# A change to a kernel

A Trainium2 kernel in raw Bass. Each change is traced through the code before it is run; then its result is given, and at the end why.

## The inputs

From the reference program:

~~~python
kernel_name = 'mk_sandwich_d1_jaxref_r4_043234'
_drawn_inputs = setup_inputs
def setup_inputs(seed: int=0):
    np.random.seed(seed)
    _w = jnp.asarray
    def _L0_attn_setup():
        import jax, jax.numpy as jnp
        import numpy as np
        D_MODEL = 256
        N_HEADS = 32
        HEAD_DIM = D_MODEL // N_HEADS
        EPS = 1e-05
        key = jax.random.key(seed)
        ks = jax.random.split(key, 6)
        B, S = (2, 512)
        scale = 1.0 / np.sqrt(D_MODEL)
        return {'x': jax.random.normal(ks[0], (B, S, D_MODEL), dtype=jnp.float32), 'Wqkv_w': jax.random.normal(ks[1], (3 * D_MODEL, D_MODEL), dtype=jnp.float32) * scale, 'Wqkv_b': jax.random.normal(ks[2], (3 * D_MODEL,), dtype=jnp.float32) * 0.01, 'gn_w': jnp.ones((D_MODEL,), dtype=jnp.float32), 'gn_b': jnp.zeros((D_MODEL,), dtype=jnp.float32), 'out_w': jax.random.normal(ks[3], (D_MODEL, D_MODEL), dtype=jnp.float32) * scale, 'out_b': jax.random.normal(ks[4], (D_MODEL,), dtype=jnp.float32) * 0.01}
    _L0_attn_in = _L0_attn_setup()
    def _L0_ffn_setup():
        import jax, jax.numpy as jnp
        import numpy as np
        TOP_K = 2
        def _ffn(x, gw, uw, dw):
            return jax.nn.silu(x @ gw.T) * (x @ uw.T) @ dw.T
        key = jax.random.key(seed)
        ks = jax.random.split(key, 8)
        w = lambda k, shape: jax.random.normal(k, shape, jnp.float32) * 0.02
        return dict(x=jax.random.normal(ks[0], (4, 512, 256), jnp.float32), gate_w=w(ks[1], (8, 256)), expert_gate=w(ks[2], (8, 704, 256)), expert_up=w(ks[3], (8, 704, 256)), expert_down=w(ks[4], (8, 256, 704)), shared_gate=w(ks[5], (704, 256)), shared_up=w(ks[6], (704, 256)), shared_down=w(ks[7], (256, 704)))
    _L0_ffn_in = _L0_ffn_setup()
    _d = {'L0_attn_x': _L0_attn_in['x'], 'L0_attn_Wqkv_w': _L0_attn_in['Wqkv_w'], 'L0_attn_Wqkv_b': _L0_attn_in['Wqkv_b'], 'L0_attn_gn_w': _L0_attn_in['gn_w'], 'L0_attn_gn_b': _L0_attn_in['gn_b'], 'L0_attn_out_w': _L0_attn_in['out_w'], 'L0_attn_out_b': _L0_attn_in['out_b'], 'L0_ffn_gate_w': _L0_ffn_in['gate_w'], 'L0_ffn_expert_gate': _L0_ffn_in['expert_gate'], 'L0_ffn_expert_up': _L0_ffn_in['expert_up'], 'L0_ffn_expert_down': _L0_ffn_in['expert_down'], 'L0_ffn_shared_gate': _L0_ffn_in['shared_gate'], 'L0_ffn_shared_up': _L0_ffn_in['shared_up'], 'L0_ffn_shared_down': _L0_ffn_in['shared_down']}
    _x0 = _d['L0_attn_x']
    _d['L0_attn_x'] = jax.random.normal(jax.random.fold_in(jax.random.key(seed), 1), (8, 512, 256), dtype=_x0.dtype)
    del _x0
    return _d
def setup_inputs(seed=0):
    import zlib
    import numpy as np
    out = dict(_drawn_inputs(seed))
    spreads = {'L0_attn_gn_w': (1.0, 0.2), 'L0_attn_gn_b': (0.0, 0.1)}
    factors = {}
    for name, (base, spread) in spreads.items():
        noise = np.random.default_rng([zlib.crc32(name.encode()), seed]).standard_normal(out[name].shape)
        drawn = base * np.exp(spread * noise) if base else spread * noise
        out[name] = jnp.asarray(drawn.astype(out[name].dtype))
    for name, factor in factors.items():
        out[name] = (out[name] * factor).astype(out[name].dtype)
    return out
~~~

## The kernel

This version passes the check below. Parts that the changes do not touch are left out, as marked.

~~~python
from contextlib import ExitStack
import concourse.bass as bass
from concourse import mybir
F32 = mybir.dt.float32
F16 = mybir.dt.float16
I32 = mybir.dt.int32
BF16 = mybir.dt.bfloat16
ALU = mybir.AluOpType
ACT = mybir.ActivationFunctionType
AX = mybir.AxisListType
P = 128
B, S, D = 8, 512, 256
HD = 8
TOK = B * S
NT = S // P
KD = D // P
E = 8
F = 704
FC = 6
GU = 2 * F
GJ = GU // P
TW = 256
TT = TW // P
NTILE = 2 * TOK // TW + E - 1
NCOL = NTILE * TT
NTB = TOK // P
EPS = 1e-5
X_SCALE = 2.0 ** 11
SLOT_GU = 2 * KD * GU
SLOT_DN = FC * 2 * D
NSLOT = E + 1
NPRE = 7
# ... lines 33 to 40 left out
START = [(-1, "busy", 12), (-1, "ln1_stats"), (-1, "busy", 4), (-1, "ln1_apply"), (-1, "turn1"), (-1, "busy", 14), (-1, "turn1_out"), (-1, "q"), (-1, "q_out"), (-1, "kv", 0),
# ... lines 42 to 47 left out
         (0, "state"), (0, "xhl"), (0, "state_out"), (0, "rows2"), (0, "logits"), (0, "prep", 3), (0, "logits_out")]
PE_FIRST, PE_SECOND = tuple(range(B)), (0, B - 1)
def turned_before(b, by_pe):
    n = sum(c < b for c in by_pe)
# ... lines 52 to 54 left out
PART = tuple((NT * lo, NT * hi) for lo, hi in PART_B)
LAST_ORDER = [("ctx",), ("G", 0), ("ctx_out",), ("G", 1), ("channel_stats",), ("H", 0), ("group_mean",), ("H", 1), ("G", 2), ("group_var",),
# ... lines 57 to 76 stand in the diff
DONE = [min(GROUP * b + 11, NTILE) for b in range(B)]
CTX, GMEAN, GVAR, OUT, TURN1, QU, TURN2, STATE, LOGIT = 0, 2, 3, 4, 6, 8, 14, 16, 17
# ... lines 79 to 81 left out
USES_FIRST = [TURN1, TURN1 + 1, QU, QU + 1] + KV_USES + [STATE]
# ... lines 83 to 90 left out
def build(nc, x_in, gu_in, dn_in, wqkv_in, wout_in, cols_in, out):
    xf = x_in.rearrange("b s d -> (b s) d")
    of = out.rearrange("b s d -> (b s) d")
    with ExitStack() as ctx:
        def sb(name, cols, dt=F32, parts=P):
            return ctx.enter_context(nc.sbuf_tensor(name, [parts, cols], dt))
        def sem(name):
            return ctx.enter_context(nc.semaphore(name))
# ... lines 99 to 102 left out
        wdn = sb("wdn", NSLOT * SLOT_DN, F16)
        att = sb("att", 5120)
# ... lines 105 to 110 left out
        xhl = sb("xhl", 2 * KD * S, F16)
# ... lines 112 to 114 left out
        rows2 = spare[:, 2 * KD * S:2 * KD * S + 2 * NT * D].rearrange("p (t h d) -> p t h d", t=NT, h=2)
        attw = sb("attw", 2816)
# ... lines 117 to 123 left out
        bias16 = attw[:, 2520:2523].bitcast(BF16)
        pick_f = wgu[:, 2 * SLOT_GU:].bitcast(F32)[:, 0:NB * P].rearrange("p (n m) -> p n m", n=NB)
        silu = sb("silu", 2 * TW)
        hf = sb("hf", 2 * TW)
        hT = sb("hT", (FC * 2 - 1) * TW, F16)
        ysb = sb("ysb", TT * D)
        ident = sb("ident", P)
        mask = sb("mask", P)
        upper = sb("upper", P)
        ones = sb("ones", P)
        iota16 = sb("iota16", P, F16)
        ones16 = sb("ones16", P, BF16)
        diag = sb("diag", 2 * P, BF16)
        iota_i = silu[:, 0:P].bitcast(I32)
        rev = sb("rev", E)
        state = sb("state", KD * P)
        logits = sb("logits", NTB * E)
        colg = sb("colg", KD * E + 16)
        gateT, colv = colg[:, 0:KD * E], colg[:, KD * E:]
        sc = sb("sc", NSLOT * 4)
        early = wgu[:, SLOT_GU:].bitcast(F32)[:, 0:KD * 3 * D].rearrange("p (k c) -> p k c", k=KD)
        LN1, GN, LNO, LN2 = range(4)
        st6a, mva, vea, rstda = (sb(f"{name}", 4 * NT * w) for name, w in (("st6", 6), ("mv", 2), ("ve", 1), ("rstd", 1)))
        st6, mv, ve, rstd = ([arr[:, NT * w * n:NT * w * (n + 1)] for n in range(4)] for arr, w in ((st6a, 6), (mva, 2), (vea, 1), (rstda, 1)))
        nmr = sb("nmr", NT)
        mhalf = sb("mhalf", NT)
        gst = sb("gst", 16)
        mx = sb("mx", 4)
        mxa = sb("mxa", 4)
        pw = sb("pw", 8)
        small = sb("small", 200)
        tokf = sb("tokf", NTB)
        posi = sb("posi", 2 * NTB, I32)
        wts = sb("wts", 2 * NTB)
        lohi_i = sb("lohi_i", 2 * NTB, I32)
        idx = sb("idx", NCOL, I32)
        gate16 = idx[:, 0:KD * E].bitcast(F16)
        idxc = gst[:, 0:8].bitcast(I32)
        yw = sb("yw", 4)
        eid = sb("eid", NTILE, I32)
        row_i = sb("row_i", 2)
        stg_gu, stg_dn = wgu[:, E * SLOT_GU:].bitcast(F32), wdn[:, E * SLOT_DN:].bitcast(F32)
        last_gu, last_dn = att[:, 0:KD * GU], att[:, KD * GU:KD * GU + FC * D]
# ... lines 167 to 177 left out
        OHB = NT
# ... lines 179 to 185 left out
        col16 = state[:, NTB:NTB + NTILE].bitcast(F16)
# ... lines 187 to 190 left out
        picked = upper[:, 0:NCOL]
# ... lines 192 to 197 left out
        ps = [ctx.enter_context(nc.psum_tensor(f"ps{i}", [P, 512], F32)) for i in range(8)]
        gu_ps, y_ps, att_ps, max_ps = ps[0:2], ps[2:4], ps[3:7], ps[7]
        const_made = sem("const_made")
# ... lines 201 to 203 left out
        wqkv_staged = sem("wqkv_staged")
        setup_link = sem("setup_link")
# ... lines 206 to 215 left out
        stage_loaded = sem("stage_loaded")
# ... lines 217 to 232 left out
        gate_loaded = sem("gate_loaded")
# ... lines 234 to 246 left out
        rows2_made = sem("rows2_made")
        x2_turned = sem("x2_turned")
        xhl_made = sem("xhl_made")
        hi_x_made = sem("hi_x_made")
        logits_made = sem("logits_made")
        mx_made = sem("mx_made")
        diag_half = sem("diag_half")
        diag_made = sem("diag_made")
        max_spread = sem("max_spread")
        max_read = sem("max_read")
        scale_made = sem("scale_made")
        prep_hi = sem("prep_hi")
        prep_lo = sem("prep_lo")
# ... lines 260 to 274 left out
        eid_made = sem("eid_made")
# ... lines 276 to 293 left out
        order_made = sem("order_made")
        order_spread = sem("order_spread")
        last_loaded = sem("last_loaded")
# ... lines 297 to 307 left out
        def wait(eng, s, value):
            if not (isinstance(value, int) and value <= 0):
                eng.wait_ge(s, value)
        def slot_gu(slot, h, k, j, n=1):
            return wgu[:, bass.ds(slot * SLOT_GU + ((h * KD + k) * GJ + j) * P, n * P)]
        def slot_dn(slot, c, h):
            return wdn[:, bass.ds(slot * SLOT_DN + (h * FC + c) * D, D)]
        def piece_of(slot, h, n):
            if n < KD:
                at = slot * SLOT_GU + (h * KD + n) * GU
                return wgu[:, at:at + GU]
            at = slot * SLOT_DN + (h * FC + (n - KD) * FC // 2) * D
            return wdn[:, at:at + FC // 2 * D]
        def staged(gu, dn, n):
            return gu[:, n * GU:(n + 1) * GU] if n < KD else dn[:, (n - KD) * FC // 2 * D:(n - KD + 1) * FC // 2 * D]
# ... lines 323 to 335 left out
        def passed(eng):
            eng.sem_inc(wait_passed, 1)
# ... lines 338 to 349 left out
        def bank_ready(pe, b, n):
# ... lines 351 to 355 left out
            if m in (TURN1, TURN1 + 1):
                done = turned_before(rnd + 1, PE_FIRST)[0]
            elif m in (TURN2, TURN2 + 1):
                done = turned_before(rnd, PE_SECOND)[0]
            else:
                done = rnd + 1 if m in USES_FIRST else rnd
            pe.wait_ge(s, done * per + count)
        def use_done(eng, b, n):
            eng.wait_ge(att_done, BANK_USES.index((b, n)) + 1)
        NG = 4
        block = ctx.enter_context(nc.Block())
        @block.sync
        def _(sp):
# ... lines 369 to 371 left out
            sp.dma_start(colg[:, 0:KD * E + 12], cols_in).then_inc(gate_loaded, 16)
            sp.dma_start(early, wqkv_in.rearrange("p (k c) -> p k c", k=KD)).then_inc(wqkv_staged, 16)
            sp.dma_start(attw[:, 1536:2048], wout_in).then_inc(setup_loaded, 16)
            def load_stage(s, gu, dn):
                sp.dma_start(gu, gu_in[s]).then_inc(stage_loaded, 16)
                sp.dma_start(dn, dn_in[s]).then_inc(stage_loaded, 16)
            def stage_slot(s):
                sp.wait_ge(prep_lo, s * NG)
# ... lines 380 to 386 left out
            def turn2(b):
# ... lines 388 to 390 left out
                for t in range(NT):
                    sp.dma_start_transpose(xhl_v[b % 2].rearrange("p h k s -> p (h k) s")[:, :, t * P:(t + 1) * P],
                                           rows2[:, t].rearrange("p h d -> p (h d)")).then_inc(x2_turned, 16)
# ... lines 394 to 486 left out
        def _(pool):
# ... lines 488 to 504 left out
            g.affine_select(out=m3, in_=m3, compare_op=ALU.is_ge, fill=0.0, base=HD - 1,
                            pattern=[[HD, P // HD], [0, HD]], channel_multiplier=-1).then_inc(const_made, 1)
            g.tensor_copy(iota16[:, :], iota_i).then_inc(const_made, 1)
# ... lines 508 to 511 left out
            g.tensor_copy(tokf[:, :], lohi_i[:, 0:NTB]).then_inc(const_made, 1)
            g.tensor_copy(rev[:, :], posi[:, 0:E]).then_inc(const_made, 1)
            g.tensor_copy(row_i[:, 0:1], lohi_i[:, 0:1]).then_inc(const_made, 1)
            def route_constants():
                g.tensor_copy(expert_at, posi[:, E:2 * E]).then_inc(const_made, 1)
                pool.wait_ge(const_made, 2)
                g.tensor_copy(upper16, upper[:, :]).then_inc(const_made, 1)
# ... lines 519 to 547 left out
            def gather_x(i, r, first):
# ... lines 549 to 552 left out
                g.tensor_copy(idxc[:, 2 * r:2 * r + 2], idx[:, bass.ds(i * TT, TT)]).then_inc(idxc_made, 1)
# ... lines 554 to 558 left out
            def scatter(i):
                pool.wait_ge(y_made, (2 * B + i + 3) * TT)
                wait(pool, scattered, 16 * TT * i)
                g.tensor_copy(idxc[:, 4:6], idx_s[:, bass.ds(i * TT, TT)]).then_inc(idxs_made, 1)
# ... lines 563 to 587 left out
            for i in range(NTILE - 3, NTILE):
                scatter(i)
                if i == NTILE - 3:
# ... lines 591 to 595 left out
        def _(act):
            a = nc.scalar
            act.sem_inc(y_made, 2 * TT)
            act.sem_inc(y_stored, 16)
            act.wait_ge(wqkv_staged, 16)
            act.wait_ge(wscale_made, 1)
            def weight_hi(lo, hi):
                a.activation(wqkvT[:, 0, :, lo:hi], early[:, :, lo:hi], ACT.Copy, scale=colv[:, 12:13]).then_inc(w_hi_made, 1)
            weight_hi(0, D)
            def gate_up(t, c, slot):
# ... lines 606 to 625 left out
            def y_out(t, u, slot, routed=None):
# ... lines 627 to 629 left out
                else:
                    wait(act, scattered, 16 * TT * routed)
# ... lines 632 to 637 left out
            def ffn_step(kind, n, t0, slot):
                t, c = t0 + n // FC, n % FC
                if kind == "H":
                    gate_up(t, c, slot)
                    if n > 0:
                        hidden_hi(t0 + (n - 1) // FC, (n - 1) % FC)
                    if n == 2 * FC - 1:
                        hidden_hi(t, c)
                elif kind == "D" and c == FC - 1:
                    y_out(t, 0, slot)
            def prep(s, n, gu, dn):
                act.wait_ge(scale_made, s + 1)
                if s == NPRE and n == KD:
                    act.wait_ge(comb_stored, 16 * len(PART))
                wait(act, prep_lo, s * NG)
                a.activation(piece_of(s, 0, n), staged(gu, dn, n), ACT.Copy, scale=pw[:, 4 + n // KD:5 + n // KD]).then_inc(prep_hi, 1)
            def route_probs(n):
                act.wait_ge(diff_made, n + 1)
                a.activation(part_of(r_p, n), part_of(r_t, n), ACT.Exp).then_inc(exp_made, 1)
            for b, step in PROGRAM:
# ... lines 658 to 662 left out
                if kind == "turn1" and b + 1 not in PE_FIRST:
                    m = turned_before(b + 1, PE_FIRST)[1]
                    act.wait_ge(xn_made, b + 2)
                    wait(act, x1_turned, 16 * NT * m)
# ... lines 667 to 678 left out
                if kind == "kv_out":
                    t = step[1]
                    use_done(act, b, KV_USES[t])
                    if t >= 2:
                        wait(act, x2_made, b + 1)
                    a.activation(kv[:, t, :], att_bank(KV_USES[t])[:, :], ACT.Copy, scale=colv[:, 13:14]).then_inc(kv_made, 1)
                if kind == "ctx_out":
                    for m in range(KD):
                        use_done(act, b, CTX + m)
                        a.copy(qT[:, m, :], att_bank(CTX + m)[:, :]).then_inc(ctx_made, 1)
                if kind == "prep":
                    prep(b, step[1], stg_gu, stg_dn)
                if kind == "lno_apply":
                    act.wait_ge(nmr_made, b + 1)
                    for t in range(NT):
                        a.activation(orow[:, t, :], att_bank(OUT + t // 2)[:, t % 2 * D:(t % 2 + 1) * D], ACT.Identity, bias=nmr[:, t:t + 1], scale=rstd[LNO][:, t:t + 1]).then_inc(o_scaled, 1)
                if kind == "xhl" and b in PE_SECOND:
                    wait(act, gu_done, 2 * FC * (b - 1))
# ... lines 697 to 699 left out
                if kind == "rows2":
                    act.wait_ge(xn2_made, b + 1)
                    wait(act, x2_turned, 16 * NT * turned_before(b, PE_SECOND)[1])
                    wait(act, xn2_stored, 16 * b)
                    a.activation(rows2[:, :, 0, :], xres, ACT.Copy, scale=X_SCALE).then_inc(rows2_hi, 1)
# ... lines 705 to 710 left out
                if kind == "logits_out":
                    use_done(act, b, LOGIT)
                    a.activation(logits[:, bass.ds(b * NT * E, NT * E)], att_bank(LOGIT)[:, 0:NT * E], ACT.Copy, scale=colv[:, 15:16]).then_inc(logits_made, 1)
            for step in TAIL:
                if step[0] in "GDH":
                    ffn_step(step[0], step[1], 2 * B - 2, 0)
            def lay_out(i, c):
                kind, s, n = LATE.get((i, c), ("", 0, 0)) if isinstance(i, int) else ("", 0, 0)
                if kind == "prep":
                    prep(s, n, *((stg_gu, stg_dn) if s < E else (last_gu, last_dn)))
            def mid(b, n, c):
                if b is not None and n == 2 and c >= 2:
                    if c == 2:
                        act.wait_ge(cmb_nmr, b + 1)
                        passed(act)
# ... lines 726 to 744 left out
            def expert_of(i):
                if isinstance(i, int) and i == E:
                    act.wait_ge(eid_made, 1)
# ... lines 748 to 768 left out
        def _(pe):
            te = nc.tensor
            pe.sem_inc(dn_done, FC)
            pe.wait_ge(const_made, 7)
# ... lines 773 to 784 left out
            def down(t, u, c, slot, tiles_out=2):
                q = t * FC + c
                if c == 0:
                    pe.wait_ge(y_made, (t + tiles_out) * TT)
                pe.wait_ge(lo_made, q + 3)
                for tt in range(TT):
                    def h(hl):
                        at = (c * 2 + hl) * TW + tt * P
                        return hT[:, at:at + P]
                    pairs = ((0, 0), (0, 1), (1, 0)) if c < FC - 1 else ((0, 0), (0, 1))
                    for n, (hh, hw) in enumerate(pairs):
                        ins = te.matmul(y_bank(u, tt), h(hh), slot_dn(slot, c, hw), start=(c == 0 and n == 0 and tt == 0),
                                        stop=(c == FC - 1 and n == 1 and tt == TT - 1))
                ins.then_inc(dn_done, 1)
            def ffn_step(kind, n, t0, b):
                t, c = t0 + n // FC, n % FC
                if kind == "G":
                    u = n // FC
                    if t == 0 and c == 0:
                        pe.wait_ge(prep_lo, NG)
                    gate_up(t, c, 0, lambda h, k: xhl_v[t // 2 % 2][:, h, k, u * TW:(u + 1) * TW], *x2_count(t // 2))
                elif kind == "D":
                    down(t, 0, c, 0)
            def spread(s):
                pe.wait_ge(diag_made, s + 2)
                wait(pe, max_read, s + 1)
                wait(pe, rank_read, ranks_taken[0])
                spreads[0] += 1
                te.matmul(max_ps[:, 0:2 * P], ones16[:, :], diag[:, :], start=True, stop=True).then_inc(max_spread, 1)
            def each(a, n):
                return a.rearrange("p (o e) -> p o e", o=1).to_broadcast([P, n, E])
            def ranks(n):
                t0, t1 = PART[n]
                pe.wait_ge(const_made, 9)
                pe.wait_ge(m_made, n + 1)
                pe.wait_ge(max_read, spreads[0])
                dst = rank_bank(n)
                te.matmul(dst, upper16, m16[:, E * t0:E * t1], start=True, stop=False)
                for b in range(PART_B[n][0]):
                    te.matmul(dst.rearrange("p (t e) -> p t e", e=E), ones16[:, :], each(bsum16[:, E * b:E * b + E], t1 - t0), start=False, stop=False)
# ... lines 825 to 829 left out
            def invert(n, g):
# ... lines 831 to 851 left out
            for b, step in PROGRAM:
# ... lines 853 to 861 left out
                if kind == "kv" and b < 0 and step[1] == 0:
                    pe.wait_ge(bias_split, 1)
                    te.transpose(max_ps[0:3 * NB, 2 * P:3 * P], bias3, ident[:, :]).then_inc(bias_turned, 1)
# ... lines 865 to 877 left out
                if kind == "kv":
# ... lines 879 to 884 left out
                    te.matmul(att_bank(KV_USES[t])[:, :], ones16[:, :], bias_blocks[:, 0:4 * P], start=False, stop=True).then_inc(att_done, 1)
# ... lines 886 to 893 left out
                if kind == "ctx":
                    pe.wait_ge(state_made, b + 1)
                    pe.wait_ge(q_made, KD * (b + 1))
                    for m in range(KD):
                        bank_ready(pe, b, CTX + m)
                        te.matmul(att_bank(CTX + m)[:, :], state[:, m * P:(m + 1) * P], qT[:, m, :], start=True, stop=True).then_inc(att_done, 1)
                if kind == "group_mean":
                    pe.wait_ge(gstat_made, 2 * b + 1)
                    bank_ready(pe, b, GMEAN)
                    te.matmul(att_bank(GMEAN)[:, 0:4], mask[:, :], gst[:, 0:4], start=True, stop=True).then_inc(att_done, 1)
                if kind == "group_var":
                    pe.wait_ge(gstat_made, 2 * b + 2)
                    bank_ready(pe, b, GVAR)
                    te.matmul(att_bank(GVAR)[:, 0:2], mask[:, :], gst[:, 8:10], start=True, stop=True).then_inc(att_done, 1)
# ... lines 908 to 932 left out
            for step in TAIL:
# ... lines 934 to 936 left out
                if kind == "route_slots":
                    ranks(step[1])
                if kind == "route_counts":
                    pe.wait_ge(logits_made, B)
                    for b in range(B):
# ... lines 942 to 950 stand in the diff
                t = 2 * B + i
                def gu(c):
                    kind, s, n = LATE.get((i, c), ("", 0, 0)) if isinstance(i, int) else ("", 0, 0)
                    if c == 0 and isinstance(i, int) and i < E:
                        pe.wait_ge(prep_lo, NG * (max(i + 1, NPRE - 1) + 1))
# ... lines 956 to 961 stand in the diff
                if before is not None:
                    down(t - 1, 1 - r, 3, before)
                gu(1)
                if before is not None:
                    down(t - 1, 1 - r, 4, before)
                gu(2)
# ... lines 968 to 977 left out
            def expert_of(i):
                if isinstance(i, int) and i == E:
                    pe.wait_ge(eid_made, 1)
# ... lines 981 to 998 left out
            for i in range(NTILE - 3, NTILE):
                last = i == NTILE - 1
                s0, s1 = s1, routed(i, i % 2, s1, s0, later=None if last else lambda: expert_of(i + 1))
            for c in (3, 4, 5):
                down(2 * B + NTILE - 1, 0, c, s0)
        @block.vector
        def _(dve):
            v = nc.vector
            dve.sem_inc(h_made, 2)
            dve.sem_inc(lo_made, 2)
            def weight_max():
                dve.wait_ge(wqkv_staged, 16)
                v.tensor_reduce(mx[:, 0:1], early, AX.XY, ALU.max, apply_absolute_value=True).then_inc(setup_link, 1)
                dve.wait_ge(gate_loaded, 16)
                v.tensor_reduce(mx[:, 1:2], gateT, AX.X, ALU.max, apply_absolute_value=True).then_inc(setup_link, 1)
                dve.wait_ge(const_made, 7)
                dve.wait_ge(setup_link, 2)
                v.tensor_scalar(diag[:, 0:P], ident[:, :], mx[:, 0:1], None, ALU.mult)
                v.tensor_scalar(diag[:, P:2 * P], ident[:, :], mx[:, 1:2], None, ALU.mult).then_inc(diag_made, 1)
            def weight_scale():
                dve.wait_ge(max_spread, 1)
                v.tensor_reduce(mxa[:, 0:2], max_ps[:, 0:2 * P].rearrange("p (a n) -> p a n", a=2), AX.X, ALU.max).then_inc(max_read, 1)
                dve.wait_ge(max_read, 1)
                v.tensor_scalar(pw[:, 0:2], mxa[:, 0:2], 2.0 ** -30, None, ALU.max).then_inc(setup_link, 1)
                dve.wait_ge(setup_link, 3)
                v.tensor_scalar(pw[:, 2:4].bitcast(I32), pw[:, 0:2].bitcast(I32), 0x7F800000, None, ALU.bitwise_and).then_inc(setup_link, 1)
                dve.wait_ge(setup_link, 4)
                v.reciprocal(pw[:, 0:2], pw[:, 2:4]).then_inc(setup_link, 1)
                dve.wait_ge(setup_link, 5)
                v.tensor_scalar(colv[:, 14:15], pw[:, 1:2], 2.0 ** 14, None, ALU.mult)
                v.tensor_scalar(colv[:, 15:16], pw[:, 3:4], 2.0 ** -14 / X_SCALE, None, ALU.mult)
                v.tensor_scalar(colv[:, 12:13], pw[:, 0:1], 2.0 ** 14, None, ALU.mult)
                v.tensor_scalar(colv[:, 13:14], pw[:, 2:3], 2.0 ** -14 / X_SCALE, None, ALU.mult).then_inc(wscale_made, 1)
                dve.wait_ge(wscale_made, 1)
            def split_bias():
# ... lines 1034 to 1059 left out
            def gate_halves():
                v.tensor_scalar(gate16[:, 0:KD * E], gateT, colv[:, 14:15], None, ALU.mult).then_inc(gate_made, 1)
# ... lines 1062 to 1100 left out
            def ffn_step(kind, n, t0, slot):
                if kind == "H":
                    gate_up(t0 + n // FC, n % FC, slot)
                    if n > 0:
                        hidden_lo(t0 + (n - 1) // FC, (n - 1) % FC)
                    if n == 2 * FC - 1:
                        hidden_lo(t0 + n // FC, n % FC)
            def prep_max(s, n, gu, dn):
                if s < E:
                    dve.wait_ge(stage_loaded, 32 * (s + 1))
                else:
                    dve.wait_ge(last_loaded, 32)
                part = staged(gu, dn, n) if n < KD else dn
                v.tensor_reduce(mx[:, n:n + 1], part, AX.X, ALU.max, apply_absolute_value=True).then_inc(mx_made, 1)
            def prep_diag(s):
                dve.wait_ge(mx_made, 3 * s + 3)
                dve.wait_ge(max_spread, s + 1)
                v.tensor_scalar(diag[:, 0:P], ident[:, :], mx[:, 0:1], None, ALU.mult).then_inc(diag_half, 1)
                v.tensor_scalar(diag[:, P:2 * P], ident[:, :], mx[:, 2:3], None, ALU.mult)
                dve.wait_ge(diag_half, s + 1)
                v.scalar_tensor_tensor(out=diag[:, 0:P], in0=ident[:, :], scalar=mx[:, 1:2], in1=diag[:, 0:P], op0=ALU.mult, op1=ALU.max).then_inc(diag_made, 1)
            def prep_scale(s, l2):
                dve.wait_ge(max_spread, s + 2)
                wait(dve, prep_lo, s * NG)
                v.tensor_reduce(mxa[:, 0:2], max_ps[:, 0:2 * P].rearrange("p (a n) -> p a n", a=2), AX.X, ALU.max).then_inc(max_read, 1)
                dve.wait_ge(max_read, s + 2)
                l2(v.tensor_scalar(pw[:, 0:2], mxa[:, 0:2], 2.0 ** -30, None, ALU.max))
                l2(v.tensor_scalar(pw[:, 2:4].bitcast(I32), pw[:, 0:2].bitcast(I32), 0x7F800000, None, ALU.bitwise_and))
                l2(v.reciprocal(pw[:, 0:2], pw[:, 2:4]))
                v.tensor_scalar(pw[:, 4:6], pw[:, 0:2], 2.0 ** 14, None, ALU.mult)
                v.tensor_scalar(scale_of(s, 0), pw[:, 2:3], 2.0 ** -14 / X_SCALE, None, ALU.mult)
                v.tensor_scalar(scale_of(s, 1), pw[:, 0:1], 2.0 ** -17 / X_SCALE, None, ALU.mult)
                l2(v.scalar_tensor_tensor(out=pw[:, 6:7], in0=pw[:, 2:3], scalar=pw[:, 2:3], in1=pw[:, 3:4], op0=ALU.mult, op1=ALU.mult))
                v.tensor_scalar(scale_of(s, 2), pw[:, 6:7], 2.0 ** -11, None, ALU.mult).then_inc(scale_made, 1)
            def prep(s, n, gu, dn):
                dve.wait_ge(prep_hi, s * NG + n + 1)
                v.scalar_tensor_tensor(out=piece_of(s, 1, n), in0=staged(gu, dn, n), scalar=pw[:, 4 + n // KD:5 + n // KD], in1=piece_of(s, 0, n),
                                       op0=ALU.mult, op1=ALU.subtract).then_inc(prep_lo, 1)
            rlinks = [0]
            def rl(ins):
                ins.then_inc(rt_link, 1)
                rlinks[0] += 1
                dve.wait_ge(rt_link, rlinks[0])
# ... lines 1144 to 1148 left out
            def route(kind, n):
# ... lines 1150 to 1172 left out
                if kind == "route_top2":
# ... lines 1174 to 1177 left out
                    with nc.allow_low_precision(reason="whole numbers up to 4"):
                        v.tensor_reduce(sums.rearrange("p (b e) -> p b e", e=E), mm.rearrange("p (b t e) -> p b e t", t=NT, e=E), AX.X, ALU.add).then_inc(m_made, 1)
# ... lines 1180 to 1190 left out
                if kind == "route_positions":
                    if n == 0:
                        v.tensor_scalar(tokf[:, 0:NTB // 2], tokf[:, 0:NTB // 2], -float(TOK // 2), None, ALU.add)
                        rl(v.tensor_scalar(tokf[:, NTB // 2:], tokf[:, NTB // 2:], 1.0 - TOK // 2, None, ALU.add))
                        dve.wait_ge(const_made, 9)
                        rl(v.tensor_copy(tok16, tokf[:, :]))
                    dve.wait_ge(ranked, n + 1)
                    at = expert_at.rearrange("p (o e) -> p o e", o=1).to_broadcast([P, count, E])
                    v.tensor_tensor(te8(xx), te8(rank_bank(n)), at, ALU.add).then_inc(rank_read, 1)
# ... lines 1200 to 1211 left out
            def one_hi(dst, lo, hi, c0, c1, made):
                shape = [P, 2, hi - lo, c1 - c0]
# ... lines 1214 to 1218 left out
            def one_lo(g):
                shape = [P, 2, OHB, P]
# ... lines 1221 to 1223 left out
            def route_indices(n):
# ... lines 1225 to 1237 left out
                v.scalar_tensor_tensor(out=idx[:, lo:hi], in0=empty, scalar=-float(TOK // 2), in1=nums, op0=ALU.mult, op1=ALU.add).then_inc(idx_made, 1)
# ... lines 1239 to 1244 left out
            for b, step in PROGRAM:
                kind = step[0]
                if kind in "GDH":
                    ffn_step(kind, step[1], 2 * b - 2, 0)
                if kind == "ln1_stats":
                    dve.wait_ge(x_loaded, 16 * (b + 2))
                    stats(lambda t: xn[:, t, :], b, LN1)
                    if b < 0:
                        weight_max()
                if kind == "ln1_apply":
                    dve.wait_ge(rstd_made[LN1], b + 2)
                    normalise(xn, LN1).then_inc(xn_made, 1)
                    if b < 0:
                        weight_scale()
# ... lines 1259 to 1273 left out
                        ins = v.tensor_tensor(state[:, m * P:(m + 1) * P], att_bank(STATE)[:, m * P:(m + 1) * P], mask[:, :], ALU.mult)
                    ins.then_inc(state_made, 1)
                if kind.startswith("route"):
                    route(kind, step[1])
                if kind == "prep_max":
                    prep_max(b, step[1], stg_gu, stg_dn)
                    if b == 0 and step[1] == 0:
                        spread_bias()
                        gate_halves()
                if kind == "prep_diag":
                    prep_diag(b)
                if kind == "prep_scale":
                    prep_scale(b, lambda ins: linked(ins))
                if kind == "prep":
                    prep(b, step[1], stg_gu, stg_dn)
                if kind == "channel_stats":
# ... lines 1290 to 1325 left out
                if kind == "x2":
                    dve.wait_ge(o_scaled, NT * (b + 1))
                    dve.wait_ge(xres_loaded, 16 * (b + 1))
                    v.tensor_tensor(att[:, 0:1024], att[:, 0:1024], att[:, 2048:3072], ALU.add).then_inc(x2_made, 1)
# ... lines 1330 to 1340 left out
                if kind == "rows2":
                    dve.wait_ge(rows2_hi, b + 1)
                    v.scalar_tensor_tensor(out=rows2[:, :, 1, :], in0=xres, scalar=X_SCALE, in1=rows2[:, :, 0, :], op0=ALU.mult, op1=ALU.subtract).then_inc(rows2_made, 1)
            for step in TAIL:
# ... lines 1345 to 1354 left out
                if kind == "one_hi":
                    if step[1] == 0:
                        c3 = col16.rearrange("p (i h) -> p i h", h=TT)
# ... lines 1358 to 1370 left out
                if kind == "route_order":
# ... lines 1372 to 1380 left out
                    rl(v.tensor_reduce(order[:, 1:2], seg_oh, AX.X, ALU.add))
# ... lines 1382 to 1384 left out
                    rl(v.tensor_reduce(order[:, 2:4], s2, AX.X, ALU.add))
                    v.tensor_tensor(order[:, 4:5], order[:, 2:3], row_i[:, 1:2], ALU.add)
# ... lines 1387 to 1399 stand in the diff
                late_links[0] += 1
                dve.wait_ge(late_link, late_links[0])
            def lay_out(i, c):
                kind, s, n = LATE.get((i, c), ("", 0, 0)) if isinstance(i, int) else ("", 0, 0)
                stage = (stg_gu, stg_dn) if s < E else (last_gu, last_dn)
                if kind == "max":
                    prep_max(s, n, *stage)
                if kind == "diag":
                    prep_diag(s)
                if kind == "scale":
# ... lines 1410 to 1415 stand in the diff
                if kind == "indices":
                    route_indices(1)
# ... lines 1418 to 1421 left out
            def row_stats(rows, at, lo, hi):
# ... lines 1423 to 1429 left out
            def row_var(at, n):
                v.tensor_scalar(ve[at][:, 0:n], mv[at].rearrange("p (t s) -> p t s", s=2)[:, 0:n, 1], EPS, None, ALU.add).then_inc(cmb_ve, 1)
            def row_shift(at, n):
                v.scalar_tensor_tensor(out=cmb_shift[at][:, 0:n], in0=mv[at].rearrange("p (t s) -> p t s", s=2)[:, 0:n, 0], scalar=-1.0,
                                       in1=rstd[at][:, 0:n], op0=ALU.mult, op1=ALU.mult).then_inc(cmb_nmr, 1)
            def mid(b, n, c):
# ... lines 1436 to 1450 left out
                if n == 3 and c in (1, 3):
# ... lines 1452 to 1456 left out
                    at = slice(c - 1, c + 1)
# ... lines 1458 to 1460 left out
            def routed(i, r, slot, before, b=None, n=0):
                t = 2 * B + i
                gate_up(t, 0, slot)
                dve.wait_ge(y_made, (t + 1) * TT)
# ... lines 1465 to 1504 left out
            for h in range(2):
                at = slice(2 * h, 2 * h + 2)
                dve.wait_ge(end_norm, h + 1)
                v.tensor_tensor(x2_end[:, at], x2_end[:, at], y_end[:, at], ALU.add).then_inc(end_made, 1)
def _laid_out(inputs):
# ... lines 1510 to 1524 left out
    gu = [gate_up(f32("L0_ffn_shared_gate"), f32("L0_ffn_shared_up"))] + [gate_up(eg[e], eu[e]) for e in range(E)]
    dn = [down(f32("L0_ffn_shared_down"))] + [down(ed[e]) for e in range(E)]
# ... lines 1527 to 1550 left out
~~~

## The check

Each version is built for the chip and then run in the instruction-level simulator with its race detector on. The run must end, and the outputs must be finite and agree with the reference within bounds. A version can fail by a data race, a semaphore race, a deadlock, NaN or inf, wrong values, a read of memory that it has not written, or a refusal by the build. The simulator fills memory that was never written with NaN and refuses most reads of bytes that still belong to an earlier tile. The race detector takes semaphore waits and drains, with what follows from them, as order. Queue order serves between TensorE's matmuls and transposes, except in the row-tile case below; on another engine it does not order a compute instruction's write after an earlier compute instruction's read, whatever the distance. It also counts as data races, when nothing orders them, two engines on one PSUM bank and 32-partition quadrant, reads included; two matmuls from different row tiles of one tiling mode into one bank and quadrant; and two Pool instructions in which different Q7 cores both read or both write the same 16 partitions, the cores being counted from each operand's start partition. A wait on an engine's compute instruction covers its earlier compute instructions. Most reads of SBUF or PSUM bytes last written under another tensor's name are refused, padding included.

## Change 1, to the kernel above

~~~diff
--- before.py
+++ after.py
@@ -57,20 +57,20 @@
          ("G", 3), ("H", 2), ("G", 4), ("ctx_norm",), ("H", 3), ("H", 4), ("out",), ("route_probs", 0), ("G", 5), ("lno_stats",),
          ("D", 0), ("G", 6), ("H", 5), ("G", 7), ("D", 1), ("D", 2), ("lno_apply",), ("G", 8), ("route_norm", 0), ("route_top1", 0), ("D", 3), ("H", 6),
          ("x2",), ("H", 7), ("D", 4), ("H", 8), ("D", 5), ("ln2_apply",), ("route_top2", 0), ("H", 9), ("D", 6), ("G", 9), ("D", 7),
-         ("turn2",), ("G", 10), ("xhl",), ("H", 10), ("rows2",), ("G", 11), ("D", 8), ("logits",), ("route_weights", 0), ("D", 9), ("logits_out",), ("D", 10),
-         ("H", 11), ("route_probs", 1), ("route_slots", 0), ("D", 11)]
-TAIL = [("G", 0), ("route_positions", 0), ("H", 0), ("route_norm", 1), ("G", 1), ("route_top1", 1), ("G", 2), ("H", 1), ("D", 0), ("route_top2", 1),
-        ("one_lo", 0), ("G", 3), ("H", 2), ("route_slots", 1), ("D", 1), ("route_weights", 1), ("one_lo", 1), ("one_hi", 0), ("G", 4), ("H", 3),
-        ("D", 2), ("invert", 0), ("route_positions", 1), ("one_lo", 2), ("one_lo", 3), ("invert", 1), ("G", 5), ("H", 4), ("D", 3), ("invert", 2),
-        ("one_lo", 4), ("one_lo", 5), ("invert", 3), ("invert", 4), ("G", 6), ("one_lo", 6), ("one_lo", 7), ("one_hi", 1), ("invert", 5),
-        ("invert", 6), ("invert", 7), ("route_indices", 0), ("H", 5), ("D", 4), ("route_counts",), ("G", 7), ("H", 6), ("D", 5),
-        ("route_segments",), ("G", 8), ("H", 7), ("D", 6), ("route_order",), ("G", 9), ("H", 8), ("D", 7), ("G", 10), ("H", 9), ("D", 8),
-        ("route_table",), ("G", 11), ("H", 10), ("D", 9), ("H", 11), ("D", 10), ("D", 11)]
-PREP_AT = ((0, 2, 4, 6, 7, 8, 9, 11, 13, 15), (26, 27, 28, 29, 30, 31, 32, 34, 35, 37))
+         ("turn2",), ("G", 10), ("xhl",), ("H", 10), ("rows2",), ("G", 11), ("D", 8), ("logits",), ("route_weights", 0), ("route_slots", 0), ("D", 9), ("logits_out",),
+         ("D", 10), ("route_probs", 1), ("route_positions", 0), ("H", 11), ("D", 11)]
+TAIL = [("G", 0), ("one_lo", 0), ("route_norm", 1), ("G", 1), ("H", 0), ("route_top1", 1), ("G", 2), ("H", 1), ("D", 0), ("route_top2", 1), ("G", 3),
+        ("H", 2), ("D", 1), ("route_slots", 1), ("one_lo", 1), ("route_weights", 1), ("G", 4), ("H", 3), ("D", 2), ("route_positions", 1), ("one_hi", 0),
+        ("G", 5), ("H", 4), ("D", 3), ("one_lo", 2), ("one_lo", 3), ("invert", 0), ("invert", 1), ("G", 6), ("H", 5), ("D", 4), ("one_lo", 4), ("one_lo", 5),
+        ("G", 7), ("H", 6), ("D", 5), ("invert", 2), ("invert", 3), ("one_lo", 6), ("one_lo", 7), ("one_hi", 1), ("G", 8), ("H", 7), ("D", 6),
+        ("invert", 4), ("invert", 5), ("invert", 6), ("invert", 7), ("route_indices", 0), ("G", 9), ("H", 8), ("D", 7), ("route_counts",), ("G", 10),
+        ("H", 9), ("D", 8), ("G", 11), ("H", 10), ("D", 9), ("H", 11), ("D", 10), ("D", 11), ("route_segments",), ("route_order",)]
+PREP_AT = ((1, 4, 6, 7, 9, 20, 22, 24, 26, 28), (27, 29, 30, 31, 32, 33, 34, 35, 37, 38))
 PREP_STEPS = (("max", 0), ("max", 1), ("max", 2), ("diag", 0), ("spread", 0), ("scale", 0), ("prep", 0), ("prep", 1), ("prep", 2), ("prep", 3))
 LATE = {divmod(at, FC): (step[0], s, step[1]) for s in range(NPRE, NSLOT) for at, step in zip(PREP_AT[s - NPRE], PREP_STEPS)}
-HOT_AT = (1, 3, 5, 10, 12, 14, 16, 18)
+HOT_AT = (3, 5, 8, 10, 12, 14, 16, 18)
 LATE |= {divmod(at, FC): ("one_hi", 0, g) for g, at in enumerate(HOT_AT)}
+LATE |= {(0, 2): ("table", 0, 0)}
 LATE |= {divmod(HOT_AT[-1] + 3, FC): ("indices", 0, 0)}
 INVERT_AT = {divmod(at + 2, FC): g for g, at in enumerate(HOT_AT)}
 GROUP = 4
@@ -942,9 +942,6 @@
                         ins = te.matmul(att_ps[3][:, E * b:B * E].rearrange("p (t e) -> p t e", e=E), ones16[:, :], each(bsum16[:, E * b:E * b + E], B - b),
                                         start=(b == 0), stop=(b == B - 1))
                     ins.then_inc(counted, 1)
-                if kind == "route_order":
-                    pe.wait_ge(order_made, 1)
-                    te.matmul(att_ps[2][:, 0:NCOL], ones[:, :], picked, start=True, stop=True).then_inc(order_spread, 1)
                 if kind == "invert":
                     invert(0, step[1])
             def routed(i, r, slot, before, later=None):
@@ -956,6 +953,9 @@
                     gate_up(t, c, slot, lambda h, k: xt16[:, r, h, k, :], xt_turned[r], 16 * (i + 2 - r))
                     if kind == "spread":
                         spread(s)
+                    if isinstance(i, int) and (i, c) == (0, 0):
+                        pe.wait_ge(order_made, 1)
+                        te.matmul(att_ps[2][:, 0:NCOL], ones[:, :], picked, start=True, stop=True).then_inc(order_spread, 1)
                     if isinstance(i, int) and (i, c) in INVERT_AT:
                         invert(1, INVERT_AT[i, c])
                 gu(0)
@@ -1387,13 +1387,13 @@
                     rl(v.tensor_scalar(order[:, 5:6], order[:, 3:4], -1.0, float(E), ALU.mult, ALU.add))
                     v.tensor_scalar(picked[:, 0:NTILE], ident[:, 0:NTILE], order[:, 4:5], None, ALU.mult)
                     v.tensor_scalar(picked[:, NTILE:NCOL], ident[:, 0:NTILE], order[:, 5:6], None, ALU.mult).then_inc(order_made, 1)
-                if kind == "route_table":
-                    dve.wait_ge(order_spread, 1)
-                    c3 = col16.rearrange("p (i h) -> p i h", h=TT)
-                    for h in range(TT):
-                        v.tensor_scalar(c3[:, E:, h], att_ps[2][:, E:NTILE], float(TT), float(h), ALU.mult, ALU.add)
-                    rl(v.tensor_scalar(eid[:, :], att_ps[2][:, NTILE:NCOL], 1.0, float(E), ALU.add, ALU.min))
-                    dve.sem_inc(eid_made, 1)
+            def route_table():
+                dve.wait_ge(order_spread, 1)
+                c3 = col16.rearrange("p (i h) -> p i h", h=TT)
+                for h in range(TT):
+                    v.tensor_scalar(c3[:, E:, h], att_ps[2][:, E:NTILE], float(TT), float(h), ALU.mult, ALU.add)
+                rl(v.tensor_scalar(eid[:, :], att_ps[2][:, NTILE:NCOL], 1.0, float(E), ALU.add, ALU.min))
+                dve.sem_inc(eid_made, 1)
             late_links = [0]
             def ll(ins):
                 ins.then_inc(late_link, 1)
@@ -1410,6 +1410,8 @@
                     prep_scale(s, ll)
                 if kind == "prep":
                     prep(s, n, *stage)
+                if kind == "table":
+                    route_table()
                 if kind == "one_hi":
                     wait(dve, rest_used, n - 1)
                     one_hi(oh_rest[n % 2], OHB * n, OHB * (n + 1), STATIC, NCOL, rest_hi_made)
~~~

### Trace

1. The hunks, in order.
 - LAST_ORDER and TAIL: `("route_slots", 0)` moves ahead of D 9, and `("route_probs", 1)` and `("route_positions", 0)` ahead of H 11. In TAIL the `one_lo`, `one_hi` and `invert` steps are respaced. `route_segments` and `route_order` go to the end, and `route_table` leaves the list.
 - PREP_AT, HOT_AT, LATE: slots 7 and 8 are prepared at other indices (mx, diag, max_ps, pw), HOT_AT is shifted, and `("table", 0, 0)` is added at (0, 2).
 - PE: the `order_spread` matmul into `att_ps[2]` (ps[5]) moves from TAIL to `gu(0)` of routed tile 0.
 - DVE: `route_table` becomes a function, and `lay_out` calls it.

2. Do LATE keys collide? A later `|=` would silently drop a step.
 - Slot 7: 1, 4, 6, 7, 9, 20, 22, 24, 26, 28. Slot 8: 27, 29, 30, 31, 32, 33, 34, 35, 37, 38.
 - Hot: 3, 5, 8, 10, 12, 14, 16, 18. Table: 2. Indices: 18+3=21.
 - All are distinct, so nothing is lost. Inverts fall at 5, 7, 10, 12, 14, 16, 18, 20 and live in their own dict.

3. Order chain. DVE finishes `picked` with `.then_inc(order_made, 1)` at the end of TAIL. PE runs `gate_up` of (0,0), then `pe.wait_ge(order_made, 1)`, then the matmul. DVE's `route_table` waits on `order_spread` at (0,2).
 - Could this be a cycle? `order_made` depends on `route_segments`, hence on `counted`, which PE issues before G 10 of TAIL. PE's `order_made` wait at (0,0) therefore rests on DVE TAIL work and `counted`. DVE's (0,2) needs PE's (0,0), whose gate_up and order matmul precede gu(1) on PE.
 - DVE steps before (0,2) include the gate_ups and `("max", 0)` at 1, which waits on `stage_loaded` 256. That load is freed by `prep_lo` of slot 6 (28), made in PROGRAM. No cycle appears.

4. Who reads the table's results first? `c3[:, E:, h]` is read by the late `one_hi(..., STATIC, NCOL, ...)`, first at index 3, one step after the table at 2. The `rl(...)` on the eid instruction increments `rt_link` and DVE waits on it; a wait on an engine's compute instruction covers its earlier compute instructions, so the two col16 writes have landed. `eid` is first read behind `eid_made` in `expert_of(8)`, for i == E, after tile 0. The `dve.sem_inc(eid_made, 1)` stands behind the rl wait, so it cannot precede the write.

5. PSUM bank ps[5] from (0,0) to (0,2). The Trainium skill's PSUM page makes any two engines in one bank and quadrant an error, reads included. Does routed work write ps[5] while DVE reads it?
 - `gu_ps` is ps[0:2] and `y_ps` is ps[2:4]. The printed `spread` uses max_ps, ps[7].
 - The late `invert(1, 0)` comes at index 5 on PE. Its one-hot operand is made by DVE at index 3, after the table's reads, so even if its bank were ps[5] the wait for that operand would order it. The wait itself is in left-out lines.
 - Any earlier ps[5] reads by DVE precede `order_made`. The matmul's start flag clears only bits, and no late accumulation has begun. This closes.

6. `picked` is `upper[:, 0:78]`, fp32, against `ones`, fp32: the same operands as before, 78 columns, inside a bank. No printed line writes either between TAIL and (0,0).

7. `route_slots 0` now runs before `logits_out`. Could `ranks` write the bank that ACT reads for logits? Its wait is `pe.wait_ge(max_read, spreads[0])`, and `spread` waits `rank_read`; this handshake shows that rank banks share max_ps, not an att bank. `m_made` 1 comes from `route_top2 0`, before H 9. All `max_read` for issued spreads come from `weight_scale` and earlier preps, as LAST_ORDER's printed part has none.

8. `route_positions 0` before H 11 on DVE waits on `ranked` 1. PE gives it before D 9, which sits behind nothing from H 11. D 8 needs the hidden halves written with H 9, earlier on DVE. ACT's `route_probs 1` waits `diff_made` 2, which DVE makes after `logits_made` 8; ACT's `logits_out` precedes it. DVE order of routes (weights 0, probs 1, positions 0, norm 1) is unchanged. PE's `ranks(1)` waits `m_made` 2, issued on DVE after the rank_bank(0) read, so no bank conflict arises.
 - Does the earlier write of `tok16` or `xx` hit bytes still used by G 11 or D 11? Their placement is in left-out lines; nothing printed shows an overlap.

9. TAIL one-hots. `one_lo` 4, 5 now precede inverts 2, 3 in the list, and `one_lo` 6, 7 precede invert 4. Would fewer low buffers deadlock?
 - PE's invert 2 follows D 5, which needs `hidden_lo(5)` from H 6, after `one_lo` 5 on DVE. A three-slot rotation would therefore lock.
 - But the late pass makes only `one_hi`; `invert(1, g)` for all eight g has no late `one_lo`. The eight low one-hots must therefore persist, and no rotation wait is needed.
 - `one_hi 0` after `route_positions 1` has more inputs ready than before. PE's invert 0 after D 3 waits only on DVE items listed before it; `one_hi 1` precedes H 7, and invert 4 follows D 6. Closed.

10. Late one-hot rotation: `wait(dve, rest_used, n - 1)`. n=2 at 8 needs invert 0 at 5; n=3 at 10 needs invert 1 at 7; n=4 at 12 needs invert 2 at 10; n=7 at 18 needs invert 5 at 16. Each is earlier, and each invert g comes two indices after its one_hi. `route_indices(1)` at 21 follows invert 7 at 20.

11. Slot 7: max 1, 4, 6; diag 7; spread 9; scale 20; preps 22 to 28. The long gap leaves max_ps unread for eleven steps. Could an invert overwrite it? In the earlier spacing the spread at 7 with its start flag stood between accumulating inverts at 5, 7 and 12; had they shared max_ps, its bit clear would have destroyed their sums. Thus inverts use another bank. `ranks` is over by then.
 - Slot 7 is needed at i=6, where PE waits `prep_lo` 4*(7+1)=32; prep 3 is at 28, before 36. Slot 8: i=7 waits 36 at index 42; the last prep is at 38.

12. Write-after-read on DVE. `mx[:, 0:1]` for slot 8 at 27 follows the diag reads at 7; the scale at 20 waited on `max_spread` 9, which came after `diag_made` 9, so the reads are ordered. `pw` for slot 8 at 33 waits `prep_lo` 32. Prep of slot 8 overwrites stage bytes at 34; ACT waits `prep_lo` 32, so slot 7's stage reads are done.

13. `prep_max(8, 0)` at 27 now precedes slot 7's last prep at 28 and waits `last_loaded` 32. If the SP load into att waited for `prep_lo` 32, DVE would lock. That load's wait is left out. Its target is `att`, separate from the stage, so printed data demand no such wait; the low one-hots end at 20.

14. ACT's `comb_stored` wait at slot 7, n == KD (index 26), is later than before, and all ACT and DVE prep pairs match. `lay_out` already served every c value, so (0,2) and (3,2) are reached.

15. Weighing: no fault follows from printed lines. The riskiest access is `route_table`'s read of ps[5] inside routed tile 0; `dve.wait_ge(order_spread, 1)` and the later one_hi order it. Remaining doubt sits in the hidden load wait and scratch placement. The forecast is a pass.

Verdict before the run: it passes the check (chance of passing: 77 in 100).

### Result

The version passed the check. It also gave the right result on a Trainium2 chip.

## Why change 1 passed

A near version deadlocked:

~~~text
DeadlockException: Deadlock detected!
simulate(): machine quiescent with 31 timeline(s) still parked — deadlock:
  core 0 I-14315: parked on SemWait { wait: SyncWait { sync_type: semaphore, id: 165, ant_name: Some("silu_made"), wait_mode: sem_ge_imm, wait_value: Some(102), wait_reg: None }, receive_overhead_ns: 11 }
  core 0 I-224: parked on SemWait { wait: SyncWait { sync_type: semaphore, id: 190, ant_name: Some("xg_loaded1"), wait_mode: sem_ge_imm, wait_value: Some(64), wait_reg: None }, receive_overhead_ns: 0 }
[cut]
~~~

From that version to this one (the hunks that bear on the fault; 11 others are left out):

~~~diff
--- before.py
+++ after.py
@@ -66,5 +66,5 @@
         ("invert", 4), ("invert", 5), ("invert", 6), ("invert", 7), ("route_indices", 0), ("G", 9), ("H", 8), ("D", 7), ("route_counts",), ("G", 10),
         ("H", 9), ("D", 8), ("G", 11), ("H", 10), ("D", 9), ("H", 11), ("D", 10), ("D", 11), ("route_segments",), ("route_order",)]
-PREP_AT = ((1, 2, 4, 6, 7, 20, 22, 24, 26, 28), (27, 29, 30, 31, 32, 33, 34, 35, 37, 38))
+PREP_AT = ((1, 4, 6, 7, 9, 20, 22, 24, 26, 28), (27, 29, 30, 31, 32, 33, 34, 35, 37, 38))
 PREP_STEPS = (("max", 0), ("max", 1), ("max", 2), ("diag", 0), ("spread", 0), ("scale", 0), ("prep", 0), ("prep", 1), ("prep", 2), ("prep", 3))
 LATE = {divmod(at, FC): (step[0], s, step[1]) for s in range(NPRE, NSLOT) for at, step in zip(PREP_AT[s - NPRE], PREP_STEPS)}
@@ -599,12 +599,4 @@
             act.sem_inc(y_stored, 16)
             act.wait_ge(wqkv_staged, 16)
-            def squares(n, src, s):
-                done = 2 + 3 * s + (0, 2, 1)[n] if s >= 0 else n
-                wait(act, squares_summed, done - 1 if s < NPRE else done)
-                at = done % 2 * (FC * D) if s < NPRE else 0
-                a.activation(junk_of(s)[:, at:at + src.shape[-1]], src, ACT.Square, accum_out=mx[:, n:n + 1]).then_inc(squares_summed, 1)
-            squares(0, early.rearrange("p k c -> p (k c)"), -1)
-            act.wait_ge(gate_loaded, 16)
-            squares(1, gateT, -1)
             act.wait_ge(wscale_made, 1)
             def weight_hi(lo, hi):
@@ -654,13 +646,4 @@
                 elif kind == "D" and c == FC - 1:
                     y_out(t, 0, slot)
-            def prep_squares(s, n, gu, dn):
-                if s < E:
-                    act.wait_ge(stage_loaded, 32 * (s + 1))
-                else:
-                    act.wait_ge(last_loaded, 32)
-                act.wait_ge(max_spread, s + 1)
-                if s == E:
-                    act.wait_ge(prep_lo, s * NG)
-                squares((0, 2, 1)[n], staged(gu, dn, n) if n < KD else dn, s)
             def prep(s, n, gu, dn):
                 act.wait_ge(scale_made, s + 1)
@@ -736,9 +717,6 @@
             def lay_out(i, c):
                 kind, s, n = LATE.get((i, c), ("", 0, 0)) if isinstance(i, int) else ("", 0, 0)
-                stage = (stg_gu, stg_dn) if s < E else (last_gu, last_dn)
-                if kind == "max":
-                    prep_squares(s, n, *stage)
                 if kind == "prep":
-                    prep(s, n, *stage)
+                    prep(s, n, *((stg_gu, stg_dn) if s < E else (last_gu, last_dn)))
             def mid(b, n, c):
                 if b is not None and n == 2 and c >= 2:
~~~

The change puts the table step into a dict with `LATE |= {(0, 2): ("table", 0, 0)}`. In Python, this replaces any step already stored under that key. The near version's slot 7 steps began 1, 2, 4, so ("max", 7, 1) sat at (0, 2) and was overwritten. The passing version keeps key 2 free with `(1, 4, 6, 7, 9, 20, ...)`.

In the near version the sums of squares ran on ACT. Entering slot 7, `squares_summed` stood at 2 + 21 = 23, and max 0 made it 24. With max 1 gone, max 2 at index 4 reaches `wait(act, squares_summed, ...)` with done = 23 + 2 = 25. Nothing can supply that increment, so ACT parks on its own wait.

The message fits: `silu_made` 102 is 16·6 + 6, the sixth chunk of routed tile 0, which ACT would reach after index 4, assuming one increment per chunk (those lines are left out). The `xg_loaded1` wait is likely downstream. The message does not name ACT's wait.

The passing version has no sums of squares on ACT and takes maxima on DVE instead, but a lost step would still starve `dve.wait_ge(mx_made, 3 * s + 3)`: 23 against 24 (not run). The deciding rule comes from the code: one key holds one step. The version passed in the simulator and was right on the chip.

The trace in hindsight. Step 2 decided it: it listed every key and found 2 used by the table alone, which is exactly what failed in the near version. Recounted, its lists are right, as are the counts 256, 28, 32 and 36 and the rotation in step 10. 

Several closures rested on left-out lines or inference: the rank bank in step 7, the scratch in step 8, the eight low one-hots in step 9, the invert bank in step 11 and the last load's wait in step 13. The pass settles step 13's doubt about a lock, and finds no race or deadlock in the others for this schedule. The final step ranked the ps[5] read as riskiest, though the key collision caught by step 2 was the nearer danger.

To carry over. When a change adds entries to a dict-built schedule with `|=`, list every key of the new entries and the old ones; an overwritten step silently drops its semaphore increment, and a later wait for the full count can never be met.
